# A change to a kernel

A Trainium2 kernel in raw Bass for eight cores. Each change is traced through the code before it is run; then its result is given, and at the end why.

## The inputs

From the reference program:

~~~python
kernel_name = 'mk_seq_postln_d1_jaxref_1024_f1c22a'
~~~

The reference program's inputs, by name, type and shape, before any split over the cores:

~~~text
L0_attn_src: float32 [2, 8192, 1024]
L0_attn_ln1_g: float32 [1024]
L0_attn_ln1_b: float32 [1024]
L0_attn_ln2_g: float32 [1024]
L0_attn_ln2_b: float32 [1024]
L0_attn_W1: float32 [1024, 4096]
L0_attn_b1: float32 [4096]
L0_attn_W2: float32 [4096, 1024]
L0_attn_b2: float32 [1024]
L0_ffn_Wg: float32 [8, 1024]
L0_ffn_bg: float32 [8]
L0_ffn_w1: float32 [8, 2048, 1024]
L0_ffn_w2: float32 [8, 1024, 1024]
~~~

## The kernel

This version passes the check below. Parts that the changes do not touch are left out, as marked.

~~~python
import numpy as np
import ml_dtypes
from contextlib import ExitStack
import concourse.bass as bass
import concourse.mybir as mybir
from concourse.bass_utils import run_bass_kernel_spmd
F32 = mybir.dt.float32
BF16 = mybir.dt.bfloat16
U32 = mybir.dt.uint32
I32 = mybir.dt.int32
AF = mybir.ActivationFunctionType
ALU = mybir.AluOpType
NCORE = 8
B = 2
SEQ = 8192
TOK = 2048
HALO = 256
HTOK = TOK + 2 * HALO
D = 1024
NT = 16
FC = 8
H = 16
NP = H // 2
DH = 64
VW = 2 * (DH + 1)
KT = 20
CH = 4
CT = 512
DFF = 4096
NE = 8
EPS = 1e-5
SHIFT = 80.0
CAP = 640
HALF = CAP // 2
NST = CAP // 128
FAR = 65536.0
OB = TOK - CAP
NPAIR = CH * NP
NPRO = 11
NW1 = 5
NW1E = 8
NOG = 16
NR = 18
RT = 10
SPILL = NT - RT
UNITS = (((3, 0, 4),), ((4, 0, 4),), ((1, 0, 2), (6, 2, 2)), ((2, 0, 3), (0, 0, 1)), ((7, 3, 1), (5, 1, 3)))
NU = len(UNITS)
WHERE = {}
for _u, _parts in enumerate(UNITS):
    _c = 0
    for _kt, _j0, _n in _parts:
        for _i in range(_n):
            WHERE[(_kt, _j0 + _i)] = (_u, _c)
            _c += 1
FFN0 = 64
FFN1 = FFN0 + 64 * CH
SLOTS = FFN1 + 18
def up_slot(c, m):
    return FFN0 + 64 * c + m
def down_slot(c, j, nb, q):
    return FFN0 + 64 * c + 32 + 8 * j + 4 * nb + q
def pair_slot(i):
    if i < NPRO:
        return NU * i
    c, p = divmod(i, NP)
    return FFN0 + 64 * (c - 1) + NU * (p - (NPRO - NP if c == 1 else 0))
SCORES = {pair_slot(i) + u: (i, u) for i in range(NPAIR) for u in range(NU)}
VALUES = {}
LAST_VALUES = []
for _i in range(NPAIR):
    _s = pair_slot(_i) + NU
    VALUES.update({_s: (_i, (0,)), _s + 1: (_i, (1, 2)), _s + 2: (_i, (3,))})
    LAST_VALUES.append(_s + 2)
TAKEN = {s + 1: i for i, s in enumerate(LAST_VALUES)}
def half_tile(c, d):
    return (d % 4, d // 4) if c == 0 else (d // 2, d % 2)
def halves_of(t):
    c, j = divmod(t, 4)
    return 5 + j if c == 0 else 8 * c + 2 * j + 2
# ... lines 80 to 82 left out
DIRECT = (0, 1, *range(NT - 4, NT))
NORM1 = [{_first[t] + s: t for t in range(NT)} for s in range(4)]
B2_ADD = {(_first[t] + 5 if t >= 4 else up_slot(0, 24 + 2 * t)): t for t in range(NT)}
CAST, TURN = [{_first[t] + s: t for t in range(NT)} for s in (5, 7)]
# ... lines 87 to 89 left out
TURNS = sorted([(s, 0, t) for s, t in TURN.items()] + [(s, 1, t) for s, t in UTURN.items()])
def turned_before(slot, kind):
    i = next(i for i, (s, q, _) in enumerate(TURNS) if s == slot and q == kind)
    return TURNS[i - 1][1:] if i else None
LOAD_K, LOAD_V = {}, {}
# ... lines 95 to 105 left out
TAKEN_LAST = LAST_VALUES[-1] + 2
# ... lines 107 to 112 left out
def taken_count(i):
    return i + 1 + min(max(i + 1 - 2 * NP, 0), NP)
class Core:
    def __init__(self):
# ... lines 117 to 138 left out
        self.xs = dt("xs", [NE * CAP, D], BF16, kind="Internal").ap()
        self.os = dt("os", [NE * CAP, D], BF16, kind="Internal").ap()
        self.xso = dt("xso", [NE * OB, D], BF16, kind="Internal").ap()
        self.oso = dt("oso", [NE * OB, D], BF16, kind="Internal").ap()
        self.us = dt("us", [SPILL * 128, D], F32, kind="Internal").ap()
        self.out = dt("out", [TOK, D], F32, kind="ExternalOutput").ap()
        self.last_row = {n: nc.gpsimd.to_reg(n) for n in (NE * CAP - 1, (NE - 1) * CAP - 1, (NE - 2) * CAP - 1, NE * OB - 1)}
# ... lines 146 to 148 left out
    def memory(self):
        nc = self.nc
        self.at = (nc.sbuf_base + 31) // 32 * 32
        def put(name, shape, dtype, at=None):
            size = 4 if dtype in (F32, U32, I32) else 2
            for n in shape[1:]:
                size *= n
            if at is None:
                at = self.at
                self.at += (size + 31) // 32 * 32
            return nc.alloc_sbuf_tensor_at(name, shape, dtype, offset=at)
# ... lines 160 to 188 left out
        self.warm = put("warm", [128, 1], F32)
        arena = self.at
        self.w2s = put("w2s", [128, 32, D], BF16)
        hid = self.at
        self.h = put("h", [128, 32, CT], BF16)
        ring = self.at
        self.w1s = put("w1s", [128, NW1, 1024], BF16)
        self.yt = put("yt", [128, FC, CT], BF16)
        self.e = put("e", [128, 8, 1024], BF16)
        self.kq = put("kq", [128, 2, 1024], BF16)
        self.vt = put("vt", [128, 2, 8 * VW], BF16)
        self.rows1 = put("rows1", [128, 2, D], F32)
        rows = self.at
        self.rows2 = put("rows2", [128, 2, D], F32)
        tiles = self.at
        self.x0s = put("x0s", [128, RT, D], F32)
        bf = self.at
        self.ub = put("ub", [128, 2, D], BF16)
        self.uT = put("uT", [128, D], BF16)
        self.yb = put("yb", [128, D], BF16)
        self.msk = put("msk", [128, 256], BF16)
        self.rz = put("rz", [128, 2, 8], F32)
        self.w1e = put("w1e", [128, NW1E, 1024], BF16, hid + 32768 + 2048 * NW1 + 8192)
        self.tmp = put("tmp", [128, 512], F32, bf + 6144)
        self.xr = put("xr", [128, 2, D], F32, rows - 8192)
        self.ep = put("ep", [128, 2 * NU, 1024], BF16, hid)
        self.kqp = put("kqp", [128, 4, 1024], BF16, hid + 2 * NU * 2048)
        self.tmpp = put("tmpp", [128, 512], F32, hid + 2 * NU * 2048 + 8192)
        self.vtp = put("vtp", [128, 3, 8 * VW], BF16, tiles + 8 * 4096)
        self.e1 = (put("e1a", [128, FC, 2048], BF16, ring), put("e1b", [128, FC, 2048], BF16, arena))
        self.e2 = (put("e2a", [128, FC, D], BF16, ring + 32768), put("e2b", [128, FC, D], BF16, arena + 32768))
        self.u4 = put("u4", [128, 4, D], F32, arena + 49152)
        self.u2 = put("u2", [128, 2, D], F32, rows)
        self.xrow = put("xrow", [128, 4, D], BF16, rows)
        self.og = put("og", [128, NOG, D], BF16, ring)
        self.sq = put("sq", [128, NT, D], BF16, arena)
        end = self.at
        self.at = hid
        self.xt = put("xt", [128, 2, FC, CAP], BF16)
        self.a = put("a", [128, FC, CAP], BF16)
        self.spl = put("spl", [128, 2, NT * 2], F32)
        self.wlast = put("wlast", [128, NT], F32)
        self.sort = put("sort", [128, 6, NT], F32)
        self.rowlast = put("rowlast", [128, NT], U32)
        self.var4 = put("var4", [128, 4], F32)
        self.shift = put("shift", [128, NT], F32)
        self.at = bf
        self.sg = put("sg", [128, 3, HALF], BF16)
        self.osb = put("osb", [128, 3, D], BF16)
        self.at = end
    def x(self, t):
        return self.x0s[:, t % RT, :]
    def added(self, t):
        i = DIRECT.index(t)
        return (self.x0s[:, 8 + t, :] if t < 2 else self.xr[:, t % 2, :]), 16 * (i // 2 + 1), i
    def u(self, t):
        return self.u4[:, t, :] if t < 4 else self.u2[:, t - 4, :] if t < SPILL else self.x(t)
    def exps(self, n):
        return (self.ep, n % (2 * NU), 2 * NU) if n < NU * NPRO else (self.e, n % 8, 8)
    def keys(self, i):
        if i < NPRO:
            return self.kqp, i % 4, self.d_k[i % 4], 16 * (i // 4 + 1)
        i -= NPRO
        return self.kq, i % 2, self.d_k[4 + i % 2], 16 * (i // 2 + 1)
    def values(self, i):
        if i < NPRO:
            return self.vtp, i % 3, self.d_v[i % 3], 16 * (i // 3 + 1)
        i -= NPRO
        return self.vt, i % 2, self.d_v[3 + i % 2], 16 * (i // 2 + 1)
    def w1(self, n):
        p = W1_AT[n][0]
        return self.w1s[:, p, :] if p < NW1 else self.w1e[:, p - NW1, :]
    def banks(self):
        nc = self.nc
        def banks(*wanted):
            with ExitStack() as ctx:
                return [ctx.enter_context(nc.psum_tensor(n, [128, c], d)) for n, c, d in wanted]
# ... lines 266 to 272 left out
        found = banks(*six, ("pob0", 512, F32), ("pob1", 512, F32))
        self.pgu, self.pob = [found[2 * i:2 * i + 2] for i in range(3)], found[6:8]
        self.px = banks(*[(n + "_x", c, d) for n, c, d in six], ("px0", 1024, BF16), ("px1", 1024, BF16))[6:8]
    def semaphores(self):
        sem = self.nc.alloc_semaphore
# ... lines 278 to 302 left out
        self.silued = sem("silued")
        self.out_left = sem("out_left")
        self.squared = sem("squared")
        self.done_scalar = sem("done_scalar")
# ... lines 307 to 309 left out
        self.scaled = sem("scaled")
        self.attended = sem("attended")
        self.sums1 = sem("sums1")
        self.spread1 = sem("spread1")
        self.mul1 = sem("mul1")
        self.y_done = sem("y_done")
        self.z_done = sem("z_done")
        self.sums2 = sem("sums2")
        self.spread2 = sem("spread2")
        self.mul2 = sem("mul2")
        self.add2 = sem("add2")
        self.x_added = sem("x_added")
        self.sums3 = sem("sums3")
        self.spread3 = sem("spread3")
        self.u_done = sem("u_done")
        self.zeroed = sem("zeroed")
        self.routed = sem("routed")
        self.counts = sem("counts")
        self.split = sem("split")
        self.turn_odd = sem("turn_odd")
        self.acted = sem("acted")
        self.out_right = sem("out_right")
        self.summed = sem("summed")
        self.total = sem("total")
        self.done_vector = sem("done_vector")
        self.var1, self.inv1 = sem("var1"), sem("inv1")
        self.var2, self.inv2 = sem("var2"), sem("inv2")
        self.var3, self.inv3 = sem("var3"), sem("inv3")
        self.scale_step = sem("scale_step")
        self.d_msk, self.d_idb, self.d_gc, self.d_back = sem("d_msk"), sem("d_idb"), sem("d_gc"), sem("d_back")
        self.d_small, self.d_wg, self.d_zero = sem("d_small"), sem("d_wg"), sem("d_zero")
        self.d_x = [sem(f"d_x{c}") for c in range(CH)]
        self.d_k = [sem(f"d_k{i}") for i in range(6)]
        self.d_v = [sem(f"d_v{i}") for i in range(5)]
        self.d_w2 = [[sem(f"d_w2{nb}{q}") for q in range(2)] for nb in range(2)]
        self.d_w1 = [sem(f"d_w1{i}") for i in range(NW1 + NW1E)]
        self.d_b2 = [sem(f"d_b2{i}") for i in range(4)]
        self.d_xa = [sem(f"d_xa{i}") for i in range(2)]
        self.d_xr = [sem(f"d_xr{i}") for i in range(2)]
        self.d_sp = [sem(f"d_sp{i}") for i in range(2)]
        self.d_scat = [[sem(f"d_sc{r}{k}") for k in range(2)] for r in range(2)]
        self.d_e = [[sem(f"d_e{b}_{g}") for g in range(FC // 2 + 1)] for b in range(2)]
        self.d_row = [sem(f"d_row{i}") for i in range(4)]
        self.d_os = [sem(f"d_os{i}") for i in range(3)]
        self.d_og = [sem(f"d_og{i}") for i in range(NOG // 2)]
        self.d_out = sem("d_out")
    def block(self, e, g):
        if g < FC:
            return self.e1[e % 2][:, g, :], bass.AP(
                self.w1tt.tensor, (e * FC + g) * 128 * 2048, [[2048, 128], [1, 2048]])
        g -= FC
        return self.e2[e % 2][:, 4 * g:4 * g + 4, :], bass.AP(
            self.w2r.tensor, e * 128 * 8192 + 4096 * g, [[8192, 128], [1024, 4], [1, 1024]])
def tensor_front(k):
    pe = k.nc.tensor
    for s in range(SLOTS):
        if s in SCORES:
            i, u = SCORES[s]
            n = NU * i + u
            kq, at, loaded, count = k.keys(i)
            if u == 0:
                pe.wait_ge(loaded, count)
            if i >= NPRO:
                ps = k.ps0
                pe.wait_ge(k.exped, n)
            else:
                ps = k.ps[n % 2]
                if n >= 2:
                    pe.wait_ge(k.exped, n - 1)
            col = 0
            for kt, j0, nb in UNITS[u]:
                for h in range(2):
                    r = slice(64 * h, 64 * h + 64)
                    ins = pe.matmul(ps[:, 512 * h + 128 * col:512 * h + 128 * (col + nb)],
                                    kq[r, at, 128 * kt:128 * kt + 128],
                                    kq[r, at, HALO + 128 * j0:HALO + 128 * (j0 + nb)], start=True, stop=True)
# ... lines 386 to 448 left out
        if t is not None:
            if t == 0:
                pe.wait_ge(k.d_idb, 16)
            pe.wait_ge(k.y_cast, t + 1)
            tensor_turn(k, pe, s, 0, k.yb[:]).then_inc(k.y_turned, 1)
# ... lines 454 to 477 left out
def tensor_turn(k, pe, slot, kind, rows):
    if before := turned_before(slot, kind):
        pe.wait_ge((k.y_ready, k.u_ready)[before[0]], before[1] + 1)
    for kc in range(FC):
        ins = pe.transpose(k.pyt[:, 128 * kc:128 * kc + 128], rows[:, 128 * kc:128 * kc + 128], k.idb[:])
    return ins
def tile_rows(st):
    return ((0, 2), (256, 2), (512, 1), (1, 2), (257, 2))[st]
def tile_cols(st):
    return (0, 128, None, HALF, HALF + 128)[st]
def table_tile(table, e, st):
    row, step = tile_rows(st)
    return bass.AP(table.tensor, (CAP * e + row) * D, [[step * D, 128], [1, D]])
def turned_cols(k, e, st):
    b, at = e % 2, tile_cols(st)
    if at is None:
        return ((k.xt[:, b, :, 256:HALF], 0, 2, 64), (k.xt[:, b, :, HALF + 256:CAP], 1, 2, 64))
    return ((k.xt[:, b, :, at:at + 128], 0, 1, 128),)
TURNED_AT = [{1: 3, 3: 4, **{5 + 2 * i: 5 + i for i in range(NST)}}]
TURNED_AT += [{2 + 3 * i: NST * e + NST + i for i in range(NST)} for e in range(1, NE - 1)] + [{}]
def wait_turned(k, engine, n):
    engine.wait_ge(k.turn_even, (n + 1) // 2)
    if n > 1:
        engine.wait_ge(k.turn_odd, n // 2)
def tensor_experts(k):
    pe = k.nc.tensor
# ... lines 504 to 508 left out
    for e in range(NE):
# ... lines 510 to 512 left out
        for h in range(2):
            if e == 0:
                wait_turned(k, pe, 5 if h else 3)
            elif h == 0:
                wait_turned(k, pe, NST * (e + 1))
            for g in range(FC):
                u = 16 * e + 8 * h + g
# ... lines 520 to 534 left out
                if u % 16 in TURNED_AT[e]:
                    if e:
                        pe.wait_ge(k.out_left, NST * e)
                        pe.wait_ge(k.out_right, NST * e)
                    tensor_rows(k, pe, TURNED_AT[e][u % 16])
        pe.reg_load(n_third, k.cnt8[0:1, 24 + e:25 + e])
        pe.move_shape([third], [[(1, n_third)]])
        for st in range(NST):
            n = NST * e + st
            if st == 0:
                pe.wait_ge(k.d_e[b][FC // 2], 32 * (e // 2 + 1))
                pe.wait_ge(k.acted, 16 * e + 8)
                if e + 1 < NE:
                    wait_turned(k, pe, NST * (e + 2))
            if st == 2:
                pe.wait_ge(k.acted, 16 * e + 16)
            for nb in range(2):
                if n:
                    pe.wait_ge(k.out_right if nb else k.out_left, n)
                for jc in range(FC):
                    w2 = k.e2[b][:, jc, 512 * nb:512 * nb + 512]
                    rows = k.a[:, jc, 128 * st:128 * st + 128]
                    if st == 2:
                        ins = pe.matmul(k.pob[nb][:].shape_from_register(third), rows, w2.shape_from_register(third),
                                        start=(jc == 0), stop=(jc == FC - 1))
                    else:
                        ins = pe.matmul(k.pob[nb][:], rows, w2, start=(jc == 0), stop=(jc == FC - 1))
                ins.then_inc(k.expert_out, 1)
def tensor_rows(k, pe, n):
    pe.wait_ge(k.d_row[n % 4], 16 * (n // 4 + 1))
    if n >= 2:
        pe.wait_ge(k.turn_odd if n % 2 else k.turn_even, n // 2)
    for kc in range(FC):
        ins = pe.transpose(k.px[n % 2][:, 128 * kc:128 * kc + 128], k.xrow[:, n % 4, 128 * kc:128 * kc + 128], k.idb[:])
    ins.then_inc(k.turned, 1)
def scalar_front(k):
    act = k.nc.scalar
    act.wait_ge(k.set, 1)
    for s in range(SLOTS):
        if FFN0 < s <= FFN1 and (s - 1 - FFN0) % 64 < 32:
# ... lines 575 to 578 left out
            act.wait_ge(k.upped, n + 1)
            act.activation(k.h[:, m, :], k.pr[m % 2][:], AF.Relu, bias=k.b1s[:, m:m + 1], scale=1.0
                           ).then_inc(k.hidden, 1)
        if s in SCORES:
# ... lines 583 to 590 left out
            else:
                if i >= 2:
                    act.wait_ge(k.valued, i - 1)
                ps = k.ps[n % 2]
            act.activation(e[:, place, :], ps[:], AF.Exp, bias=k.shiftc[:, 0:1], scale=1.0).then_inc(k.exped, 1)
        t = TURN.get(s - 1)
        if t is not None:
            act.wait_ge(k.y_turned, t + 1)
            act.activation(k.yt[:, :, 128 * (t % 4):128 * (t % 4) + 128],
                           bass.AP(k.pyt, 0, [[1024, 128], [128, FC], [1, 128]]), AF.Copy, bias=0.0, scale=1.0
                           ).then_inc(k.y_ready, 1)
        t = UTURN.get(s - 1)
        if t is not None:
            act.wait_ge(k.u_turned, t + 1)
            act.activation(k.uT[:], k.pyt[:], AF.Copy, bias=0.0, scale=1.0).then_inc(k.u_ready, 1)
        t = CAST.get(s)
        if t is not None:
            act.wait_ge(k.y_done, t + 1)
            if t:
                act.wait_ge(k.y_turned, t)
            act.activation(k.yb[:], k.x(t), AF.Copy, bias=0.0, scale=1.0).then_inc(k.y_cast, 1)
        t = UCAST.get(s)
        if t is not None:
            act.wait_ge(k.u_done, t + 1)
            if t == 1:
                act.wait_ge(k.d_zero, 64)
            if t >= 2:
                act.wait_ge(k.d_scat[t % 2][0], 16 * (t // 2))
                act.wait_ge(k.d_scat[t % 2][1], 16 * (t // 2))
                act.wait_ge(k.u_turned, t - 1)
            act.activation(k.ub[:, t % 2, :], k.x(t), AF.Copy, bias=0.0, scale=1.0).then_inc(k.u_cast, 1)
        t = RANK.get(s)
        if t is not None:
            act.wait_ge(k.routed, NR * t + 2)
            act.activation(k.wts[:, t, 1:2], k.v8[:, t % 2, 0:1], AF.Exp, bias=k.v8[:, t % 2, 1:2], scale=-1.0
                           ).then_inc(k.second_weight, 1)
def scalar_experts(k):
    act = k.nc.scalar
    act.activation(k.warm[:], k.shiftc[:], AF.Silu, bias=0.0, scale=1.0)
    scalar_rows(k, act, 0)
    scalar_rows(k, act, 2)
    for e in range(NE):
        for u in range(16 * e, 16 * e + 16):
            act.wait_ge(k.gated, u + 1)
            if u >= 3:
                act.wait_ge(k.acted, u - 2)
            act.activation(k.sg[:, u % 3, :], k.pgu[u % 3][0][:, 0:HALF], AF.Silu, bias=0.0, scale=1.0
                           ).then_inc(k.silued, 1)
            n = TURNED_AT[e].get(u % 16, 1)
            if n % 2 == 0:
                scalar_rows(k, act, n)
        for n in range(NST * e, NST * e + NST):
            act.wait_ge(k.expert_out, 2 * n + 1)
            if n >= 3:
                act.wait_ge(k.d_os[n % 3], 16 * (n // 3))
            act.activation(k.osb[:, n % 3, 0:512], k.pob[0][:], AF.Copy, bias=0.0, scale=1.0).then_inc(k.out_left, 1)
            if e == NE - 1:
                act.wait_ge(k.expert_out, 2 * n + 2)
                act.activation(k.osb[:, n % 3, 512:1024], k.pob[1][:], AF.Copy, bias=0.0, scale=1.0
                               ).then_inc(k.out_right, 1)
def scalar_rows(k, act, n):
    act.wait_ge(k.turned, n + 1)
    parts = turned_cols(k, *divmod(n, NST))
    for out, at, step, cols in parts:
        ins = act.activation(out, bass.AP(k.px[0], at, [[1024, 128], [128, FC], [step, cols]]), AF.Copy, bias=0.0, scale=1.0)
    ins.then_inc(k.turn_even, 1)
def vector_front(k):
    v = k.nc.vector
    v.memset(k.shiftc[:], -SHIFT).then_inc(k.set, 1)
    v.memset(k.ones[:], 1.0).then_inc(k.set, 1)
    v.memset(k.half[:], -0.5).then_inc(k.set, 1)
    v.memset(k.macc[:], 0.0).then_inc(k.set, 1)
    v.wait_ge(k.d_msk, 16)
    for s in range(SLOTS):
        if FFN0 < s <= FFN1 and (s - 1 - FFN0) % 64 >= 32 and (s - FFN0) % 4 == 0:
            c, d = (s - 1 - FFN0) // 64, ((s - 1 - FFN0) % 64 - 32) // 4
            j, nb = half_tile(c, d)
            t = 4 * c + j
            v.wait_ge(k.downed, 8 * c + d + 1)
            v.wait_ge(k.d_b2[t % 4], 16 * (t // 4 + 1))
            z = k.x0s[:, t % RT, 512 * nb:512 * nb + 512]
            v.tensor_add(z, z, k.pr[d % 2][:]).then_inc(k.z_done, 1)
        if s in TAKEN:
            vector_take(k, v, TAKEN[s])
        if s in SCORES:
            vector_mask(k, v, *SCORES[s])
        if s == up_slot(0, 31):
            v.memset(k.ub[:, 1, :], 0.0).then_inc(k.zeroed, 1)
# ... lines 679 to 683 left out
    v.tensor_copy(n, k.pl[0:1, 0:8]).then_inc(k.counts, 1)
    v.max(k.v8[0:1, 0, :], k.pl[0:1, 0:8]).then_inc(k.counts, 1)
    v.wait_ge(k.counts, 2)
    v.tensor_copy(k.cnt8[0:1, 8:9], k.v8[0:1, 0, 0:1]).then_inc(k.counts, 1)
    v.tensor_scalar(cols, n, 0.5, 0.75, ALU.mult, ALU.add).then_inc(k.counts, 1)
    v.tensor_scalar(third, n, -512.0, 512.0, ALU.add, ALU.mult).then_inc(k.counts, 1)
    v.wait_ge(k.counts, 5)
    v.tensor_scalar(k.cnt8[0:1, 24:32], third, 512.0, 1.0, ALU.min, ALU.max).then_inc(k.counts, 1)
    v.tensor_scalar(k.cnt8[0:1, 16:24], cols, float(HALF), 1.0, ALU.min, ALU.max).then_inc(k.counts, 1)
def vector_mask(k, v, i, u):
    n = NU * i + u
# ... lines 695 to 727 left out
def vector_norm1(k, v, s):
# ... lines 729 to 739 left out
    if t is not None:
        x = k.x(t)
        v.wait_ge(k.d_gc, 32)
        v.wait_ge(k.inv1, t + 1)
        v.scalar_tensor_tensor(x, x, k.stats[:, t, 0:1], k.rows1[:, 0, :], ALU.subtract, ALU.mult).then_inc(k.mul1, 1)
# ... lines 745 to 749 left out
def vector_norm2(k, v, s):
# ... lines 751 to 764 left out
    if t is not None:
        x = k.x(t)
        v.wait_ge(k.d_gc, 64)
        v.wait_ge(k.inv2, t + 1)
        v.scalar_tensor_tensor(x, x, k.stats[:, t, 0:1], k.rows2[:, 0, :], ALU.subtract, ALU.mult).then_inc(k.mul2, 1)
# ... lines 770 to 777 left out
        xr, count, _ = k.added(t)
# ... lines 779 to 799 left out
def vector_route(k, v, s):
    t = RANK.get(s)
    if t is not None:
# ... lines 803 to 807 left out
        v.wait_ge(k.routed, n + 1)
        v.max(k.v8[:, t % 2, :], lg).then_inc(k.routed, 1)
        v.wait_ge(k.routed, n + 2)
        v.max_index(k.i8[:], k.v8[:, t % 2, :], lg).then_inc(k.routed, 1)
# ... lines 812 to 845 left out
def vector_split(k, v):
# ... lines 847 to 856 left out
    v.wait_ge(k.split, 2)
    v.tensor_tensor(lo, half(1, 0), half(1, 1), ALU.min).then_inc(k.split, 1)
    v.tensor_tensor(hi, half(1, 0), half(1, 1), ALU.max).then_inc(k.split, 1)
    v.tensor_tensor(first, half(1, 0), half(1, 1), ALU.is_le).then_inc(k.split, 1)
    v.wait_ge(k.split, 5)
# ... lines 862 to 876 left out
    v.tensor_copy(col(k.rowi, 1), hi).then_inc(k.split, 1)
    v.tensor_tensor(half(0, 0), half(0, 0), half(0, 1), ALU.min).then_inc(k.split, 1)
    v.tensor_mul(w, w, first).then_inc(k.split, 1)
    v.wait_ge(k.split, 20)
    v.tensor_copy(k.rowlast[:], half(0, 0)).then_inc(k.split, 1)
    v.tensor_add(w, w, w1).then_inc(k.split, 1)
    v.tensor_add(first, w0, w1).then_inc(k.split, 1)
    v.wait_ge(k.split, 23)
    v.tensor_mul(w0, w, late).then_inc(k.split, 1)
    v.wait_ge(k.split, 24)
    v.tensor_sub(w1, first, w0).then_inc(k.split, 1)
def vector_experts(k):
    v = k.nc.vector
    vector_rows(k, v, 1)
    vector_split(k, v)
    row = 0
    for e in range(NE):
        for u in range(16 * e, 16 * e + 16):
            v.wait_ge(k.silued, u + 1)
            if e and u == 16 * e:
                v.wait_ge(k.expert_out, 2 * NST * e)
            h, g = divmod(u % 16, FC)
            for at, step, c0, c1 in ((384 if h else 0, 1, 0, 256), (256 + h, 2, 256, HALF)):
                ins = v.tensor_mul(bass.AP(k.a, CAP * g + at, [[FC * CAP, 128], [step, c1 - c0]]),
                                   k.sg[:, u % 3, c0:c1], k.pgu[u % 3][1][:, c0:c1])
            ins.then_inc(k.acted, 1)
            n = TURNED_AT[e].get(u % 16, 0)
            if n % 2:
                vector_rows(k, v, n)
            if e == NE - 1:
                vector_sum(k, v, row)
                row += 1
        if e < NE - 1:
            for n in range(NST * e, NST * e + NST):
                v.wait_ge(k.expert_out, 2 * n + 2)
                if n >= 3:
                    v.wait_ge(k.d_os[n % 3], 16 * (n // 3))
                v.tensor_copy(k.osb[:, n % 3, 512:1024], k.pob[1][:]).then_inc(k.out_right, 1)
                if e == NE - 2 and n > NST * e:
                    for i in range(2):
                        vector_sum(k, v, row)
                        row += 1
    while row < 2 * NT:
        vector_sum(k, v, row)
        row += 1
    for g, (t0, t1) in enumerate(GROUPS):
        for t in range(t0, t1):
            x = k.u(t)
            v.wait_ge(k.d_og[t // 2], 96)
            v.scalar_tensor_tensor(x, k.og[:, t, :], k.wlast[:, t:t + 1], x, ALU.mult, ALU.add,
                                   accum_out=k.stats[:, t, 0:1]).then_inc(k.total, 1)
            for q in FINISHED.get(t, ()):
                vector_finish(k, v, q)
def vector_rows(k, v, n):
    v.wait_ge(k.turned, n + 1)
    parts = turned_cols(k, *divmod(n, NST))
    for out, at, step, cols in parts:
        ins = v.tensor_copy(out, bass.AP(k.px[1], at, [[1024, 128], [128, FC], [step, cols]]))
    ins.then_inc(k.turn_odd, 1)
def vector_sum(k, v, i):
    q, t = divmod(i, NT)
    x = k.u(t)
    if i in (0, 4):
        v.wait_ge(k.d_back, 16 * (SPILL if i else 4))
    v.wait_ge(k.d_og[i // 2 % 8], 32 * (i // 16 + 1))
    if q:
        v.wait_ge(k.summed, t + 1)
    v.scalar_tensor_tensor(x, k.og[:, i % NOG, :], k.wmain[:, t, q:q + 1], x, ALU.mult, ALU.add).then_inc(k.summed, 1)
def vector_finish(k, v, t):
    if t in BY_VECTOR:
        x = k.u(t)
        v.wait_ge(k.scale_step, 4 * group_of(t) + 4)
        v.tensor_scalar(x, x, k.inv[:, t:t + 1], k.shift[:, t:t + 1], ALU.mult, ALU.add).then_inc(k.done_vector, 1)
GROUPS = ((0, 4), (4, 8), (8, 12), (12, 14), (14, 16))
def group_of(t):
    return next(g for g, (t0, t1) in enumerate(GROUPS) if t0 <= t < t1)
FINISHED = {6: (0, 1), 7: (2, 3), 10: (4, 5), 11: (6, 7), 14: (8, 9), 15: (10, 11, 12, 13, 14, 15)}
BY_VECTOR = (1, 2, 3, 5, 7, 9, 10, 11, 13, 15)
BY_SCALAR = (0, 4, 6, 8, 12, 14)
def scalar_end(k):
    act = k.nc.scalar
    for g, (t0, t1) in enumerate(GROUPS):
        for t in range(t0, t1):
            act.wait_ge(k.total, t + 1)
            act.activation(k.sq[:, t, :], k.u(t), AF.Square, bias=k.stats[:, t, 0:1], scale=-float(D),
                           accum_out=k.stats[:, t, 1:2]).then_inc(k.squared, 1)
            for q in FINISHED.get(t, ()):
                scalar_finish(k, act, q)
def scalar_finish(k, act, t):
    if t in BY_SCALAR:
        x = k.u(t)
        act.wait_ge(k.scale_step, 4 * group_of(t) + 4)
        act.activation(x, x, AF.Identity, bias=k.shift[:, t:t + 1], scale=k.inv[:, t:t + 1]).then_inc(k.done_scalar, 1)
def gpsimd_front(k):
    g = k.nc.gpsimd
# ... lines 972 to 976 left out
    for s in range(SLOTS):
# ... lines 978 to 1024 left out
        if s == _second[NT - 1] + _late[4] + 1:
            g.wait_ge(k.x_added, len(DIRECT))
            load_block(k, g, 0, FC + 1)
        t = B2_ADD.get(s)
# ... lines 1029 to 1059 left out
def gpsimd_inverse(k, g, t, at, var, inv):
    va = k.var[:, at + t % 2:at + t % 2 + 1]
    g.tensor_scalar_add(va, k.stats[:, t, 1:2], EPS).then_inc(var, 1)
    g.wait_ge(var, t + 1)
    g.tensor_tensor(k.inv[:, t:t + 1], va, k.half[:, 0:1], ALU.pow).then_inc(inv, 1)
def load_k(k, g, i):
    c, p = divmod(i, NP)
    kq, at, loaded, _ = k.keys(i)
    g.dma_start(out=kq[:, at, :], in_=bass.AP(
        k.x0f.tensor, 128 * p * HTOK + CT * c, [[HTOK, 128], [1, 2 * CT]])).then_inc(loaded, 16)
def load_v(k, g, i):
    c, p = divmod(i, NP)
    vt, at, loaded, _ = k.values(i)
    g.dma_start(out=vt[:, at, :], in_=bass.AP(
        k.x0v.tensor, p * 128 * KT * VW + 4 * c * VW, [[KT * VW, 128], [1, 8 * VW]])).then_inc(loaded, 16)
def load_w1(k, g, n):
    g.dma_start(out=k.w1(n), in_=bass.AP(
        k.W1p.tensor, (n % 32) * 128 * 1024, [[1024, 128], [1, 1024]])).then_inc(k.d_w1[W1_AT[n][0]], 16)
def load_block(k, g, e, b):
    out, in_ = k.block(e, b)
    g.dma_start(out=out, in_=in_).then_inc(k.d_e[e % 2][b // 2], 16)
def scatter(k, g, table, rows, data, last):
    return g.indirect_dma_start(out=table, out_offset=bass.IndirectOffsetOnAxis(ap=rows, axis=0), in_=data,
                                in_offset=None, bounds_check=k.last_row[last], oob_is_err=False)
def gather(k, g, out, table, rows, last):
    return g.indirect_dma_start(out=out, out_offset=None, in_=table,
                                in_offset=bass.IndirectOffsetOnAxis(ap=rows, axis=0),
                                bounds_check=k.last_row[last], oob_is_err=False)
def gpsimd_experts(k):
    g = k.nc.gpsimd
    for st in range(4):
        g.wait_ge(k.d_row[st], 16)
    for b in range(FC + 2):
        load_block(k, g, 1, b)
    for e in range(NE):
        if e == NE - 1:
            gpsimd_sums(k, g)
        if e == 1:
            for t in range(4):
                g.dma_start(out=k.u(t), in_=spilled(k, t)).then_inc(k.d_back, 16)
        if e == NE - 2:
            g.wait_ge(k.turned, NST * NE)
            for t in range(4, SPILL):
                g.dma_start(out=k.u(t), in_=spilled(k, t)).then_inc(k.d_back, 16)
        if e + 2 < NE:
            for b in range(FC + 2):
                if b < FC:
                    g.wait_ge(k.gated, 16 * e + 9 + b)
                if b == FC:
                    g.wait_ge(k.expert_out, 2 * NST * (e + 1))
                load_block(k, g, e + 2, b)
    for q in range(3):
        g.wait_ge(k.d_os[q], 16 * len(range(q, NST * NE, 3)))
    for i, (t0, t1) in enumerate(GROUPS):
        for t in range(*((0, 9), (9, 13), (13, NT))[i] if i < 3 else (0, 0)):
            g.wait_ge(k.summed, NT + t + 1)
            gather_last(k, g, t)
        gpsimd_scales(k, g, i, t0, t1)
def gpsimd_sums(k, g):
    g.wait_ge(k.split, 25)
    g.wait_ge(k.gated, 16 * (NE - 1))
    for i in range(2 * NT):
        q, t = divmod(i, NT)
        if t == 0:
            for d in range(3):
                g.wait_ge(k.d_os[d], 16 * len(range(d, NST * (NE - 2 + q), 3)))
        if q:
            g.wait_ge(k.summed, t + 1)
        n = (NE - 2 + q) * CAP
        gather(k, g, k.og[:, i % NOG, :], k.os[0:n, :], k.rowi[:, t, q:q + 1], n - 1).then_inc(k.d_og[i // 2 % 8], 16)
def gather_last(k, g, t):
    gather(k, g, k.og[:, t, :], k.os, k.rowlast[:, t:t + 1], NE * CAP - 1).then_inc(k.d_og[t // 2], 16)
def gpsimd_scales(k, g, i, t0, t1):
    n = t1 - t0
    col = lambda at: bass.AP(k.stats, 2 * t0 + at, [[2 * NT, 128], [2, n]])
    g.wait_ge(k.squared, t1)
    g.tensor_scalar(k.var4[:, 0:n], col(1), 1.0 / D ** 3, EPS, ALU.mult, ALU.add).then_inc(k.scale_step, 1)
    g.tensor_scalar_mul(k.shift[:, t0:t1], col(0), -1.0 / D).then_inc(k.scale_step, 1)
    g.wait_ge(k.scale_step, 4 * i + 1)
    g.tensor_tensor(k.inv[:, t0:t1], k.var4[:, 0:n], k.half[:, 0:n], ALU.pow).then_inc(k.scale_step, 1)
    g.wait_ge(k.scale_step, 4 * i + 3)
    g.tensor_mul(k.shift[:, t0:t1], k.shift[:, t0:t1], k.inv[:, t0:t1]).then_inc(k.scale_step, 1)
def sync_front(k):
    sp = k.nc.sync
    row = lambda src: bass.AP(src.tensor, 0, [[0, 128], [1, D]])
    sp.dma_start(out=k.msk[:], in_=k.mski).then_inc(k.d_msk, 16)
    for t in range(4):
        load_x(k, sp, t)
    sp.dma_start(out=k.idb[:], in_=k.idbi).then_inc(k.d_idb, 16)
    sp.dma_start(out=k.rows1[:, 0, :], in_=row(k.g1)).then_inc(k.d_gc, 16)
    sp.dma_start(out=k.rows1[:, 1, :], in_=row(k.c1)).then_inc(k.d_gc, 16)
    sp.dma_start(out=k.b1s[:], in_=k.b1).then_inc(k.d_small, 16)
    sp.dma_start(out=k.tri[:], in_=k.trii).then_inc(k.d_small, 16)
    sp.dma_start(out=k.rt8[:], in_=bass.AP(k.rtab.tensor, 0, [[0, 128], [8, 3], [1, 8]])).then_inc(k.d_small, 16)
    sp.dma_start(out=k.bgr[:], in_=bass.AP(k.bgi.tensor, 0, [[0, 128], [1, NE]])).then_inc(k.d_small, 16)
    for s in range(SLOTS):
# ... lines 1156 to 1163 left out
        if s == up_slot(0, 31):
            sp.wait_ge(k.d_gc, 32)
            sp.dma_start(out=k.rows2[:, 0, :], in_=row(k.g2)).then_inc(k.d_gc, 16)
            sp.dma_start(out=k.rows2[:, 1, :], in_=row(k.c2)).then_inc(k.d_gc, 16)
        if s == up_slot(0, 40):
            sp.wait_ge(k.zeroed, 1)
# ... lines 1170 to 1172 left out
        t = UNIT.get(s - 1)
        if t is not None and t < SPILL:
            sp.wait_ge(k.u_done, t + 1)
            sp.dma_start(out=spilled(k, t), in_=k.x(t)).then_inc(k.d_sp[t % 2], 16)
        t = UNIT.get(s - 4)
        if t is not None and t < SPILL:
            sp.wait_ge(k.d_sp[t % 2], 16 * (t // 2 + 1))
            sp.wait_ge(k.u_cast, t + 1)
# ... lines 1181 to 1185 left out
        t = XADD.get(s - 1)
        if t in DIRECT:
            if t < 2:
                sp.wait_ge(k.x_added, t + 1)
                load_x(k, sp, t + 8)
            elif t < NT - 2:
                sp.wait_ge(k.x_added, t - NT + 7)
                load_xr(k, sp, t + 2)
def load_xr(k, sp, t):
    sp.dma_start(out=k.added(t)[0], in_=bass.AP(k.x0.tensor, 128 * t * D, [[D, 128], [1, D]])
                 ).then_inc(k.d_xr[t % 2], 16)
def spilled(k, t):
    return bass.AP(k.us.tensor, 128 * t * D, [[D, 128], [1, D]])
def load_x(k, sp, t):
    sp.dma_start(out=k.x(t), in_=bass.AP(k.x0.tensor, 128 * t * D, [[D, 128], [1, D]])
                 ).then_inc(k.d_x[t // 4], 16)
def sync_experts(k):
    sp = k.nc.sync
    for r in range(2):
        for q in range(2):
            sp.wait_ge(k.d_scat[r][q], 16 * (NT // 2))
    for n in range(4):
        sync_rows(k, sp, n)
    for e in range(NE):
        for n in range(NST * (e + 1) + 4 if e else 4, min(NST * (e + 2) + 4, NST * NE)):
            sync_rows(k, sp, n)
        for n in range(NST * e, NST * e + NST):
            sp.wait_ge(k.out_left, n + 1)
            sp.wait_ge(k.out_right, n + 1)
            sp.dma_start(out=table_tile(k.os, e, n % NST), in_=k.osb[:, n % 3, :]).then_inc(k.d_os[n % 3], 16)
def sync_rows(k, sp, n):
    if n >= 4:
        sp.wait_ge(k.turned, n - 3)
    sp.dma_start(out=k.xrow[:, n % 4, :], in_=table_tile(k.xs, *divmod(n, NST))).then_inc(k.d_row[n % 4], 16)
def sync_end(k):
    sp = k.nc.sync
    for t in range(NT):
        if t in BY_VECTOR:
            sp.wait_ge(k.done_vector, BY_VECTOR.index(t) + 1)
        else:
            sp.wait_ge(k.done_scalar, BY_SCALAR.index(t) + 1)
        sp.dma_start(out=bass.AP(k.out.tensor, 128 * t * D, [[D, 128], [1, D]]), in_=k.u(t)
                     ).then_inc(k.d_out, 16)
    sp.wait_ge(k.d_out, 16 * NT)
def meet(k):
    k.nc.all_engine_barrier(sems_to_clear=range(k.ovT.num, k.ov_read.num + 1))
def over_tables_vector(k):
    v, o = k.nc.vector, k.ovs
    flat = lambda x: bass.AP(x, 0, [[NT * 2, 128], [1, NT * 2]])
    f = o[:, 0, :]
    v.memset(k.xt[:, 0, 0, 0:CAP], 0.0).then_inc(k.ovV, 1)
    v.memset(k.xt[:, 0, 1, 0:CAP], 0.0).then_inc(k.ovV, 1)
    v.tensor_single_scalar(f, flat(k.row), 0.5 * FAR, ALU.is_ge).then_inc(k.ovV, 1)
    v.wait_ge(k.ovV, 3)
    v.scalar_tensor_tensor(o[:, 1, :], f, -FAR, flat(k.row), ALU.mult, ALU.add).then_inc(k.ovV, 1)
    v.wait_ge(k.ovV, 4)
    v.scalar_tensor_tensor(o[:, 1, :], flat(k.ek), float(OB - CAP), o[:, 1, :], ALU.mult, ALU.add).then_inc(k.ovV, 1)
    v.tensor_scalar(o[:, 2, :], f, -FAR, FAR - CAP, ALU.mult, ALU.add).then_inc(k.ovV, 1)
    v.wait_ge(k.ovV, 6)
# ... lines 1245 to 1248 left out
    for t in range(NT):
        if t >= 3:
            v.wait_ge(k.ov_scattered, 32 * (t - 2))
        if t == 0:
            v.wait_ge(k.ov_read, 16 * SPILL)
        v.tensor_copy(k.osb[:, t % 3, :], k.u(t)).then_inc(k.ovV, 1)
def over_tables_sync(k):
    sp = k.nc.sync
    for t in range(SPILL):
        sp.dma_start(out=k.u(t), in_=spilled(k, t)).then_inc(k.ov_read, 16)
    sp.wait_ge(k.ovV, 2)
    for n in range(2 * NE):
        if n >= 4:
            sp.wait_ge(k.ovq[n % 4], 16 * (n // 4))
        table = (k.xso, k.oso)[n // NE]
        sp.dma_start(out=bass.AP(table.tensor, n % NE * OB * D, [[11 * D, 128], [D, 11], [1, D]]),
                     in_=bass.AP(k.xt, 0, [[2 * FC * CAP, 128], [0, 11], [1, D]])).then_inc(k.ovq[n % 4], 16)
def over_tables_gpsimd(k):
    g = k.nc.gpsimd
    for q in k.ovq:
        g.wait_ge(q, 64)
    for t in range(NT):
        g.wait_ge(k.ovV, 10 + t)
        for q in range(2):
            if t or q:
                g.wait_ge(k.ov_scattered, 32 * t + 16 * q)
            scatter(k, g, k.xso, k.ovi[:, 2 * t + q:2 * t + q + 1], k.osb[:, t % 3, :], NE * OB - 1
                    ).then_inc(k.ov_scattered, 16)
    g.wait_ge(k.ov_scattered, 32 * NT)
def over_expert(k, e, r):
    nc = k.nc
    n_rows = min(CAP, TOK - CAP * r)
    halves = 2 if n_rows > HALF else 1
    n = n_rows // halves
# ... lines 1283 to 1290 left out
def over_expert_gpsimd(k, e):
    for b in range(FC + 2):
        out, in_ = k.block(e, b)
        k.nc.gpsimd.dma_start(out=out, in_=in_).then_inc(k.ov_weights, 16)
def over_expert_sync(k, base, n_rows, units, tiles):
    sp = k.nc.sync
    sp.dma_start_transpose(out=k.xt[:, 0, :, 0:n_rows], in_=bass.AP(k.xso.tensor, base * D, [[D, n_rows], [1, D]])
                           ).then_inc(k.ovq[0], 16)
    for st in range(tiles):
        sp.wait_ge(k.ovS, units + st + 1)
        sp.wait_ge(k.ovV, units + st + 1)
        sp.dma_start(out=bass.AP(k.oso.tensor, (base + 128 * st) * D, [[D, 128], [1, D]]), in_=k.osb[:, st % 3, :]
                     ).then_inc(k.ovq[1 + st % 3], 16)
    for q in range(min(tiles, 3)):
        sp.wait_ge(k.ovq[1 + q], 16 * len(range(q, tiles, 3)))
def over_expert_tensor(k, e, r, n, units, tiles):
    pe, b = k.nc.tensor, e % 2
# ... lines 1308 to 1320 left out
    for st in range(tiles):
# ... lines 1322 to 1324 left out
        for nb in range(2):
            for jc in range(FC):
                ins = pe.matmul(k.pob[nb][:], k.a[:, jc, 128 * st:128 * st + 128],
                                k.e2[b][:, jc, 512 * nb:512 * nb + 512], start=(jc == 0), stop=(jc == FC - 1))
        ins.then_inc(k.ovT, 1)
def over_expert_scalar(k, n, units, tiles):
    act = k.nc.scalar
    for u in range(units):
        act.wait_ge(k.ovT, u + 1)
        if u >= 3:
            act.wait_ge(k.ovV, u - 2)
        act.activation(k.sg[:, u % 3, 0:n], k.pgu[u % 3][0][:, 0:n], AF.Silu, bias=0.0, scale=1.0).then_inc(k.ovS, 1)
    for st in range(tiles):
        act.wait_ge(k.ovT, units + st + 1)
        if st >= 3:
            act.wait_ge(k.ovq[1 + st % 3], 16 * (st // 3))
        act.activation(k.osb[:, st % 3, 0:512], k.pob[0][:], AF.Copy, bias=0.0, scale=1.0).then_inc(k.ovS, 1)
def over_expert_vector(k, n, units, tiles):
    v = k.nc.vector
    for u in range(units):
        h, g = divmod(u, FC)
        v.wait_ge(k.ovS, u + 1)
        v.tensor_mul(k.a[:, g, n * h:n * h + n], k.sg[:, u % 3, 0:n], k.pgu[u % 3][1][:, 0:n]).then_inc(k.ovV, 1)
    for st in range(tiles):
        v.wait_ge(k.ovT, units + st + 1)
        if st >= 3:
            v.wait_ge(k.ovq[1 + st % 3], 16 * (st // 3))
        v.tensor_copy(k.osb[:, st % 3, 512:1024], k.pob[1][:]).then_inc(k.ovV, 1)
def over_sums_vector(k):
    v, o = k.nc.vector, k.ovs
    for i in range(2 * NT):
        t, q = divmod(i, 2)
        v.memset(k.osb[:, q, :], 0.0).then_inc(k.ovV, 1)
        v.wait_ge(k.ov_gathered, 16 * i + 16)
        v.scalar_tensor_tensor(k.u(t), k.osb[:, q, :], o[:, 2, i:i + 1], k.u(t), ALU.mult, ALU.add
                               ).then_inc(k.ovV, 1)
        v.wait_ge(k.ovV, 2 * i + 2)
def over_sums_sync(k):
    sp = k.nc.sync
    sp.wait_ge(k.ovV, 4 * SPILL)
    for t in range(SPILL):
        sp.dma_start(out=spilled(k, t), in_=k.u(t)).then_inc(k.ovq[0], 16)
    sp.wait_ge(k.ovq[0], 16 * SPILL)
def over_sums_gpsimd(k):
    g = k.nc.gpsimd
    for i in range(2 * NT):
        if i:
            g.wait_ge(k.ov_gathered, 16 * i)
        g.wait_ge(k.ovV, 2 * i + 1)
        gather(k, g, k.osb[:, i % 2, :], k.oso, k.ovi[:, i:i + 1], NE * OB - 1).then_inc(k.ov_gathered, 16)
    for b in range(FC + 2):
        out, in_ = k.block(0, b)
        g.dma_start(out=out, in_=in_).then_inc(k.ov_back, 16)
    g.wait_ge(k.ov_back, 16 * (FC + 2))
# ... lines 1379 to 1434 left out
def _core_inputs(core, inputs, shared=None):
# ... lines 1436 to 1440 left out
    x0 = np.zeros((HTOK, D), dtype=np.float32)
    s0, s1 = max(lo, 0), min(lo + HTOK, SEQ)
    x0[s0 - lo:s1 - lo] = np.asarray(src[b], dtype=np.float32)[s0:s1]
    ok = ((np.arange(HTOK) + lo >= 0) & (np.arange(HTOK) + lo < SEQ)).astype(np.float32)
# ... lines 1445 to 1473 left out
_CACHE = {}
def _get_nc():
    if "nc" not in _CACHE:
        _CACHE["nc"] = build()
    return _CACHE["nc"]
def run_cores(inputs):
    nc = _get_nc()
    shared = _prep_shared(inputs)
    in_maps = [_core_inputs(c, inputs, shared) for c in range(NCORE)]
    return run_bass_kernel_spmd(nc, in_maps, core_ids=list(range(NCORE)))
def kernel(**inputs):
    res = run_cores(inputs)
    out = np.zeros((B, SEQ, D), dtype=np.float32)
    for c in range(NCORE):
        b, p = c // 4, c % 4
        out[b, TOK * p:TOK * (p + 1)] = res.results[c]["out"]
    return out
~~~

## The check

Each version is built for the chip and then run in the instruction-level simulator with its race detector on. The run must end, and the outputs must be finite and agree with the reference within bounds. A version can fail by a data race, a semaphore race, a deadlock, NaN or inf, wrong values, a read of memory that it has not written, or a refusal by the build. The simulator fills memory that was never written with NaN and refuses most reads of bytes that still belong to an earlier tile. The race detector takes semaphore waits and drains, with what follows from them, as order. Queue order serves between TensorE's matmuls and transposes, except in the row-tile case below; on another engine it does not order a compute instruction's write after an earlier compute instruction's read, whatever the distance. It also counts as data races, when nothing orders them, two engines on one PSUM bank and 32-partition quadrant, reads included; two matmuls from different row tiles of one tiling mode into one bank and quadrant; and two Pool instructions in which different Q7 cores both read or both write the same 16 partitions, the cores being counted from each operand's start partition. A wait on an engine's compute instruction covers its earlier compute instructions. Most reads of SBUF or PSUM bytes last written under another tensor's name are refused, padding included.

## Change 1, to the kernel above

~~~diff
--- before.py
+++ after.py
@@ -40,6 +40,8 @@
 NW1 = 5
 NW1E = 8
 NOG = 16
+NOA = 6
+NSA = NST * (NE - 2)
 NR = 18
 RT = 10
 SPILL = NT - RT
@@ -219,6 +221,7 @@
         self.e2 = (put("e2a", [128, FC, D], BF16, ring + 32768), put("e2b", [128, FC, D], BF16, arena + 32768))
         self.u4 = put("u4", [128, 4, D], F32, arena + 49152)
         self.u2 = put("u2", [128, 2, D], F32, rows)
+        self.osa = put("osa", [128, NOA, D], BF16, arena + 49152)
         self.xrow = put("xrow", [128, 4, D], BF16, rows)
         self.og = put("og", [128, NOG, D], BF16, ring)
         self.sq = put("sq", [128, NT, D], BF16, arena)
@@ -336,7 +339,8 @@
         self.var2, self.inv2 = sem("var2"), sem("inv2")
         self.var3, self.inv3 = sem("var3"), sem("inv3")
         self.scale_step = sem("scale_step")
-        self.d_msk, self.d_idb, self.d_gc, self.d_back = sem("d_msk"), sem("d_idb"), sem("d_gc"), sem("d_back")
+        self.d_msk, self.d_idb, self.d_gc = sem("d_msk"), sem("d_idb"), sem("d_gc")
+        self.d_back = [sem(f"d_back{i}") for i in range(2)]
         self.d_small, self.d_wg, self.d_zero = sem("d_small"), sem("d_wg"), sem("d_zero")
         self.d_x = [sem(f"d_x{c}") for c in range(CH)]
         self.d_k = [sem(f"d_k{i}") for i in range(6)]
@@ -350,9 +354,20 @@
         self.d_scat = [[sem(f"d_sc{r}{k}") for k in range(2)] for r in range(2)]
         self.d_e = [[sem(f"d_e{b}_{g}") for g in range(FC // 2 + 1)] for b in range(2)]
         self.d_row = [sem(f"d_row{i}") for i in range(4)]
-        self.d_os = [sem(f"d_os{i}") for i in range(3)]
+        self.d_os = [sem(f"d_os{i}") for i in range(NOA)]
         self.d_og = [sem(f"d_og{i}") for i in range(NOG // 2)]
         self.d_out = sem("d_out")
+    def output(self, n):
+        if n < NSA:
+            return self.osa[:, n % NOA, :], self.d_os[n % NOA], 16 * (n // NOA)
+        n -= NSA
+        return self.osb[:, n % 3, :], self.d_os[n % 3], 16 * (NSA // NOA + n // 3) if n >= 3 else 0
+    def stored(self, engine, n):
+        last = [len(range(q, min(n, NSA), NOA)) for q in range(NOA)]
+        for q in range(3):
+            last[q] += len(range(q, max(n - NSA, 0), 3))
+        for q in range(NOA):
+            engine.wait_ge(self.d_os[q], 16 * last[q])
     def block(self, e, g):
         if g < FC:
             return self.e1[e % 2][:, g, :], bass.AP(
@@ -641,12 +656,13 @@
                 scalar_rows(k, act, n)
         for n in range(NST * e, NST * e + NST):
             act.wait_ge(k.expert_out, 2 * n + 1)
-            if n >= 3:
-                act.wait_ge(k.d_os[n % 3], 16 * (n // 3))
-            act.activation(k.osb[:, n % 3, 0:512], k.pob[0][:], AF.Copy, bias=0.0, scale=1.0).then_inc(k.out_left, 1)
+            out, store, free = k.output(n)
+            if free:
+                act.wait_ge(store, free)
+            act.activation(out[:, 0:512], k.pob[0][:], AF.Copy, bias=0.0, scale=1.0).then_inc(k.out_left, 1)
             if e == NE - 1:
                 act.wait_ge(k.expert_out, 2 * n + 2)
-                act.activation(k.osb[:, n % 3, 512:1024], k.pob[1][:], AF.Copy, bias=0.0, scale=1.0
+                act.activation(out[:, 512:1024], k.pob[1][:], AF.Copy, bias=0.0, scale=1.0
                                ).then_inc(k.out_right, 1)
 def scalar_rows(k, act, n):
     act.wait_ge(k.turned, n + 1)
@@ -909,9 +925,10 @@
         if e < NE - 1:
             for n in range(NST * e, NST * e + NST):
                 v.wait_ge(k.expert_out, 2 * n + 2)
-                if n >= 3:
-                    v.wait_ge(k.d_os[n % 3], 16 * (n // 3))
-                v.tensor_copy(k.osb[:, n % 3, 512:1024], k.pob[1][:]).then_inc(k.out_right, 1)
+                out, store, free = k.output(n)
+                if free:
+                    v.wait_ge(store, free)
+                v.tensor_copy(out[:, 512:1024], k.pob[1][:]).then_inc(k.out_right, 1)
                 if e == NE - 2 and n > NST * e:
                     for i in range(2):
                         vector_sum(k, v, row)
@@ -936,8 +953,10 @@
 def vector_sum(k, v, i):
     q, t = divmod(i, NT)
     x = k.u(t)
-    if i in (0, 4):
-        v.wait_ge(k.d_back, 16 * (SPILL if i else 4))
+    if i == 0:
+        v.wait_ge(k.d_back[0], 16 * 4)
+    if i == 4:
+        v.wait_ge(k.d_back[1], 16 * (SPILL - 4))
     v.wait_ge(k.d_og[i // 2 % 8], 32 * (i // 16 + 1))
     if q:
         v.wait_ge(k.summed, t + 1)
@@ -1094,13 +1113,13 @@
     for e in range(NE):
         if e == NE - 1:
             gpsimd_sums(k, g)
-        if e == 1:
+        if e == NE - 2:
+            k.stored(g, NSA)
             for t in range(4):
-                g.dma_start(out=k.u(t), in_=spilled(k, t)).then_inc(k.d_back, 16)
-        if e == NE - 2:
+                g.dma_start(out=k.u(t), in_=spilled(k, t)).then_inc(k.d_back[0], 16)
             g.wait_ge(k.turned, NST * NE)
             for t in range(4, SPILL):
-                g.dma_start(out=k.u(t), in_=spilled(k, t)).then_inc(k.d_back, 16)
+                g.dma_start(out=k.u(t), in_=spilled(k, t)).then_inc(k.d_back[1], 16)
         if e + 2 < NE:
             for b in range(FC + 2):
                 if b < FC:
@@ -1108,8 +1127,7 @@
                 if b == FC:
                     g.wait_ge(k.expert_out, 2 * NST * (e + 1))
                 load_block(k, g, e + 2, b)
-    for q in range(3):
-        g.wait_ge(k.d_os[q], 16 * len(range(q, NST * NE, 3)))
+    k.stored(g, NST * NE)
     for i, (t0, t1) in enumerate(GROUPS):
         for t in range(*((0, 9), (9, 13), (13, NT))[i] if i < 3 else (0, 0)):
             g.wait_ge(k.summed, NT + t + 1)
@@ -1121,8 +1139,7 @@
     for i in range(2 * NT):
         q, t = divmod(i, NT)
         if t == 0:
-            for d in range(3):
-                g.wait_ge(k.d_os[d], 16 * len(range(d, NST * (NE - 2 + q), 3)))
+            k.stored(g, NST * (NE - 2 + q))
         if q:
             g.wait_ge(k.summed, t + 1)
         n = (NE - 2 + q) * CAP
@@ -1212,7 +1229,8 @@
         for n in range(NST * e, NST * e + NST):
             sp.wait_ge(k.out_left, n + 1)
             sp.wait_ge(k.out_right, n + 1)
-            sp.dma_start(out=table_tile(k.os, e, n % NST), in_=k.osb[:, n % 3, :]).then_inc(k.d_os[n % 3], 16)
+            out, store, _ = k.output(n)
+            sp.dma_start(out=table_tile(k.os, e, n % NST), in_=out).then_inc(store, 16)
 def sync_rows(k, sp, n):
     if n >= 4:
         sp.wait_ge(k.turned, n - 3)
~~~

### Trace

1. Hunks in order.
- `NOA = 6`, `NSA = NST * (NE - 2)`: NST = 640/128 = 5, so NSA = 30.
- `osa` [128, 6, 1024] bf16 at arena+49152.
- `d_back` becomes two semaphores; `d_os` grows from 3 to 6.
- `output(n)`: buffer, semaphore and free count. `stored(engine, n)`: waits over six semaphores.
- `scalar_experts`, `vector_experts`: the copies out of `pob` take `output(n)`.
- `vector_sum`: waits on `d_back[0]` at i = 0 and `d_back[1]` at i = 4.
- `gpsimd_experts`: the u4 loads move from e = 1 to e = 6, behind `k.stored(g, NSA)`; the closing waits use `stored`.
- `gpsimd_sums`: `stored(NST*(NE-2+q))`.
- `sync_experts`: stores read `output(n)`.

2. Space. `osa` takes 6*2048 = 12288 bytes per partition: arena+49152 to 61440. `w2s` is 32*2048 = 65536 bytes from arena, so the end is inside it. `e2b` occupies arena+32768 to 49152 and `e1b` lies below it; neither touches `osa`. `u4` holds arena+49152 to 65536 and does overlap. No allocation grows because an explicit offset is used.

3. Who used the `osa` bytes before the first write? `w2s` was read by front matmuls; the ACT copy for n = 0 waits `expert_out >= 1` and the vector copy waits `>= 2`, both after those matmuls on TensorE. The weight loads preceded those matmuls. In the printed overflow routines `u4` is filled and spilled; `over_sums_sync` ends with `sp.wait_ge(k.ovq[0], 16 * SPILL)`. How overflow is placed is left out, but its reload of expert 0's blocks shows it runs before the experts. Closed as far as printed.

4. `output` by hand. The conditional expression binds only to the third member of the tuple.
- n = 0: osa[0], d_os[0], 0. n = 5: slot 5, 0.
- n = 6: slot 0, wait 16: one earlier store there. n = 17: slot 5, wait 32: stores 5, 11. n = 29: slot 5, wait 64: stores 5, 11, 17, 23.
- n = 30, 31, 32: osb[0..2], d_os[0..2], no wait.
- n = 33: m = 3, wait 16*(5+1) = 96: five osa stores and store 30. n = 39: m = 9, osb[0], 16*(5+3) = 128: five plus stores 30, 33, 36.
All match the stores that must have gone. `osb` is first written at n = 30; an earlier store from it in this phase no longer exists, so no wait is missing for its bytes. Its earlier overlay `ub` was read by scatters; SP waits all `d_scat` before `sync_rows`, whose rows lead to the PE work that ACT and DVE wait for.

5. Are the copied bytes complete? ACT writes 0:512 and DVE writes 512:1024, then SP waits `out_left` and `out_right` at n+1. All 1024 columns carry the name `osa` (or `osb`) when the DMA reads. In expert 7 ACT writes both halves, as before. Operands stay bf16 SBUF outputs from PSUM, legal for both engines.

6. `stored` counts. stored(30): five each, 80. stored(35): m = 0..4, so q0: 5+2 = 7, q1: 7, q2: 6, others 5. stored(40): q0: 5+4 = 9, q1: 8, q2: 8. They match the stores issued.

7. u4 overlay. Loads 0..3 into `u4` come after all of d_os >= 80, so stores 0..29 have read `osa`, and each store followed both copies. Later outputs use `osb`. The order is sound if 80 really means stores 24..29 are done, which step 8 tests.

8. Can wait d_os[0] >= 80 be met by a different increment? Store 24 gives the fifth 16, and store 30 also increments d_os[0]. Nothing waits on d_os[0] before copy 30, since free = 0. The same pairs exist as 25/31 on d_os[1] and 26/32 on d_os[2]. Pool's wait at e = 6 is not itself ahead of store 30. If store 30 could complete before store 24, the wait would be satisfied too early.
Search for another path. SP order: stores 20..24; e = 5: rows 34..38, stores 25..29; e = 6: `range(39, 40)` gives `sync_rows(39)`, then store 30. Row load 39 is therefore issued behind stores 24..29. TURNED_AT[6] = {2: 35, 5: 36, 8: 37, 11: 38, 14: 39}, so TensorE waits `d_row[3]` for row 39 at unit 14 of expert 6, before its output matmuls. Those feed expert_out 61, then copy 30, then store 30.
Does row 39's completion cover the stores? The Trainium skill's DMA page says HWDGE completion is not FIFO per issuing engine, but each participating SDMA engine's increment is a strongly ordered write, landing after all earlier writes from that engine. Stores and row loads alike have 128 partitions as slowest dimension on both sides, so k = 16: row 39's full count implies each engine's earlier store increments landed. Thus 24, 25 and 26 are done before 30, 31 and 32 start. The semaphore order holds on the machine, indirectly. Whether the detector draws that edge through the row load is the residual doubt.

9. `d_row` itself: row 39 shares d_row[3] with row 35, and `sync_rows(39)` waits `turned >= 36`, so row 35 was consumed. The full count for 39 is not borrowed.

10. `d_back`. Vector i = 0 waits d_back[0] >= 64: four loads, no other increment. i = 4 waits d_back[1] >= 16*(6-4) = 32: loads 4 and 5. With one semaphore the two batches, now adjacent, could have mixed; the split closes that.

11. Deadlock? Vector meets `vector_sum(0)` after copy 31. Pool at e = 6 needs stores 0..29, whose copies precede copy 30, then `turned >= 40`, which TensorE reaches at unit 14 of expert 6. The even rows' turns by ACT and odd rows' turns by DVE come before the output loops. Pool then enters e = 7: gated 112, split 25, stored(30), and gathers. None needs copy 32. Sums in e = 6: copies 31..34 make eight, rows 0..7, all in q = 0 and needing only stored(30). Then stored(35) before q = 1 gathers needs copies 30..34, which wait for nothing from q = 1. No cycle.
Pool at e = 1 lost the four loads; block loads for e = 3 keep their own waits, so nothing relied on the removed lines.

12. DRAM `os`: q = 0 gathers read rows of experts 0..5 after stored(30), q = 1 after stored(35), the last gathers after stored(40). These prefixes match `n = (NE - 2 + q) * CAP`.

13. Semaphores rise by four (three d_os, one d_back). The listed set is below the 256 on the core, of which some are reserved, though some names are left out.

14. Weighing. Buffers, counts and progress hold. The riskiest access is the reuse of d_os[0..2] at n = 30..32 against Pool's wait of 80 and the u4 loads behind it; `sync_rows(39)`, awaited by TensorE before expert 6's outputs, closes it. A pass is forecast, with a semaphore race as the main alternative.

Verdict before the run: it passes the check (chance of passing: 70 in 100).

### Result

The version passed the check. It also gave the right result on a Trainium2 chip.

## Why change 1 passed

A near version failed with a semaphore race:

~~~text
SemaphoreRace: DVE (I-23441) waits for semaphore $174 d_back >= 64, which can be met by Pool (I-23766) (incremented it to 16), Pool (I-23767) (incremented it to 32), Pool (I-23768) (incremented it to 48), Pool (I-23769) (incremented it to 64) and also by Pool (I-23768) (incremented it to 48), Pool (I-23769) (incremented it to 64), Pool (I-23771) (incremented it to 80), Pool (I-23772) (incremented it to 96): on hardware the wait may pass after either.
~~~

From that version to this one:

~~~diff
--- before.py
+++ after.py
@@ -340,5 +340,6 @@
         self.var3, self.inv3 = sem("var3"), sem("inv3")
         self.scale_step = sem("scale_step")
-        self.d_msk, self.d_idb, self.d_gc, self.d_back = sem("d_msk"), sem("d_idb"), sem("d_gc"), sem("d_back")
+        self.d_msk, self.d_idb, self.d_gc = sem("d_msk"), sem("d_idb"), sem("d_gc")
+        self.d_back = [sem(f"d_back{i}") for i in range(2)]
         self.d_small, self.d_wg, self.d_zero = sem("d_small"), sem("d_wg"), sem("d_zero")
         self.d_x = [sem(f"d_x{c}") for c in range(CH)]
@@ -953,6 +954,8 @@
     q, t = divmod(i, NT)
     x = k.u(t)
-    if i in (0, 4):
-        v.wait_ge(k.d_back, 16 * (SPILL if i else 4))
+    if i == 0:
+        v.wait_ge(k.d_back[0], 16 * 4)
+    if i == 4:
+        v.wait_ge(k.d_back[1], 16 * (SPILL - 4))
     v.wait_ge(k.d_og[i // 2 % 8], 32 * (i // 16 + 1))
     if q:
@@ -1114,8 +1117,8 @@
             k.stored(g, NSA)
             for t in range(4):
-                g.dma_start(out=k.u(t), in_=spilled(k, t)).then_inc(k.d_back, 16)
+                g.dma_start(out=k.u(t), in_=spilled(k, t)).then_inc(k.d_back[0], 16)
             g.wait_ge(k.turned, NST * NE)
             for t in range(4, SPILL):
-                g.dma_start(out=k.u(t), in_=spilled(k, t)).then_inc(k.d_back, 16)
+                g.dma_start(out=k.u(t), in_=spilled(k, t)).then_inc(k.d_back[1], 16)
         if e + 2 < NE:
             for b in range(FC + 2):
~~~

The most fragile place is the two batches of reloads, loads 0 to 3 into `u4` and loads 4 and 5 into `u2`, which this change makes adjacent. Before it, loads 0 to 3 were issued at `if e == 1:` and loads 4 and 5 at `if e == NE - 2:`, far apart. Now both batches stand under `if e == NE - 2:`, with only `g.wait_ge(k.turned, NST * NE)` between them, and that wait says nothing about whether the first four DMAs have landed.

On one `d_back`, the vector's wait for 64 can then be filled in part by increments of the second batch. The near version's message lists two sets that meet it: Pool I-23766 to I-23769, or I-23768, I-23769, I-23771 and I-23772. That wait alone then does not show that loads 0 and 1 have arrived.

Here the first four loads increment `k.d_back[0]` and the other two `k.d_back[1]`, so `v.wait_ge(k.d_back[0], 16 * 4)` needs all four and `v.wait_ge(k.d_back[1], 16 * (SPILL - 4))` needs both. The deciding rule comes from the message, and the skill's DMA page agrees: two DMAs in flight on one semaphore can fill each other's count.

The bytes themselves are safe because `k.stored(g, NSA)` waits for 80 on all six `d_os` before `u4` overwrites `osa`.

The trace in hindsight. The forecast was right, and step 10 named the hazard that the near version's run shows. Steps 4, 6 and 7 recount correctly: copy 33 waits for 96, copy 39 for 128, `stored(35)` needs 7, 7, 6, 5, 5, 5 stores, and `stored(30)` needs 80 on each semaphore.

Step 8's doubt, whether the detector accepts the order of stores 24 to 26 before 30 to 32, is settled by the pass: no race was reported there. Which edge it used is not shown. Step 3 rested partly on left-out overflow placement, and step 13 on left-out semaphores; the pass settles both for the run made.

To carry over. When a change moves two DMA batches next to each other on one semaphore, check whether a wait for the first batch's count can be filled by increments of the second; a wait on something else between them separates them only if it puts the second batch's increments after the first batch's increments or after the wait for them.
